# A change to a kernel

A Trainium2 kernel in raw Bass. Each change is traced through the code before it is run; then its result is given, and at the end why.

## The inputs

From the reference program:

~~~python
kernel_name = 'mk_gnn_resnorm_d2_gnn_r8_44e15b'
~~~

The reference program's inputs, by name, type and shape:

~~~text
x: float32 [6250, 128]
src: int32 [100000]
dst: int32 [100000]
edge_type_8: int32 [100000]
L0_gnn_bases: float32 [3, 4, 128, 128]
L0_gnn_comp: float32 [3, 8, 4]
L0_gnn_root: float32 [3, 128, 128]
L0_gnn_bias: float32 [3, 128]
L0_gnn_bn_weight: float32 [2, 128]
L0_gnn_bn_bias: float32 [2, 128]
L1_gnn_W_in: float32 [128, 64]
L1_gnn_b_in: float32 [64]
L1_gnn_W_out: float32 [64, 128]
L1_gnn_b_out: float32 [128]
~~~

## The kernel

This version passes the check below. Parts that the changes do not touch are left out, as marked.

~~~python
from contextlib import ExitStack
import numpy as np
import concourse.bass as bass
from concourse import mybir
ALU = mybir.AluOpType
ACT = mybir.ActivationFunctionType
F32 = mybir.dt.float32
F16 = mybir.dt.float16
BF16 = mybir.dt.bfloat16
I32 = mybir.dt.int32
N, E, D, H = 6250, 100000, 128, 64
R, BASES, LAYERS, HOPS = 8, 4, 3, 3
EPS = 1e-5
BW = 512
NB = -(-N // BW)
NP = NB * BW
NBLK = -(-N // 128)
NROW = NBLK * 128
LAST = N - (NBLK - 1) * 128
EP, EC = 125, 800
assert EP * EC == E
B = 16
Q = B // 2
NG = E // 256 + NB
NT = 2 * NG
NIT = -(-NT // B)
LAST_B = NT - B * (NIT - 1)
CH = 4
NCH = B // CH
LAST_CH = -(-LAST_B // CH)
NCHUNK = NCH * (NIT - 1) + LAST_CH
NTP = CH * NCHUNK
WB = 4
HI = BW // 128
TH = R * HI
DC = 6
DCOLS = DC * NIT * LAYERS
SB = 8
PB = 4
GROUP = 2 * 128
NODST = 1048576.0
NPAIR = R // 2
CROW = 2 * NBLK
CU = 16
CU2 = CU // 2
BY_ACT = 5
SU = 16
SH = SU // 2
EMPTY = 2048
RUNB = -(-NT // 128)
NSI = EC // SU
CUTS = (36, 43, NSI)
PAIR = 2048
# ... lines 54 to 56 left out
def fills(words):
    parts, at = [], 0
    while at < words:
        p = 128 if words - at >= 256 else (words - at) // 2
        per = min(EMPTY, (words - at) // p // 2 * 2)
        parts.append((at, p, per))
        at += p * per
    return parts
def build(nc, x, src, dst, etype, bases, comp, root, bias, bn_w, bn_b, w_in, b_in, w_out, b_out, out):
    with ExitStack() as ctx:
        def sb(name, shape, dt=F32):
            return ctx.enter_context(nc.sbuf_tensor(name, shape, dt))
        def sem(name):
            return ctx.enter_context(nc.semaphore(name))
        def dram(name, shape, dt=F32):
            return nc.dram_tensor(name, shape, dt).ap()
# ... lines 73 to 77 left out
        inv_sqrt_dram = dram("inv_sqrt", (NROW,))
        xT = sb("xT", [128, NP])
        agg = sb("agg", [128, NP])
        cur = sb("cur", [128, NP])
        bufD = sb("bufD", [128, NP])
        bufE = sb("bufE", [128, NP])
# ... lines 84 to 88 left out
        address = {k: sb(f"address_{k}", [EP, EC]) for k in ("dst", "src")}
        bucket = {k: sb(f"bucket_{k}", [128, NTP // 2], I32) for k in ("dst", "src")}
        bucket_pairs = sb("bucket_pairs", [128, NCHUNK], I32)
        moves = sb("moves", [1, 2, NB], I32)
        unsorted = sb("unsorted", [1, 1], I32)
        next_dst = sb("next_dst", [EP, 2], I32)
        weights = sb("weights", [128, R, D])
        bases_sb = sb("bases_sb", [128, BASES, D])
        comp_sb = sb("comp_sb", [128, LAYERS * R * BASES])
        root_sb = sb("root_sb", [128, LAYERS, D])
        bias_sb = sb("bias_sb", [128, LAYERS])
        bn_sb = sb("bn_sb", [128, 2, LAYERS - 1])
        w_in_sb = sb("w_in_sb", [128, H])
        w_out_sb = sb("w_out_sb", [H, D])
        b_in_sb = sb("b_in_sb", [H, 1])
        b_out_sb = sb("b_out_sb", [128, 1])
        iota = sb("iota", [128, BW])
        iota_types = sb("iota_types", [128, 3 * TH])
        iota16 = sb("iota16", [128, R * NBLK], F16)
        iota_group = sb("iota_group", [128, NTP // 2])
        ident = sb("ident", [128, 128])
        ident16 = sb("ident16", [128, 128], BF16)
        ones = sb("ones", [128, 128])
        mean_w = sb("mean_w", [128, 128])
        earlier = sb("earlier", [128, 128])
        zeros16 = sb("zeros16", [128, BW], F16)
        eps = sb("eps", [128, 1])
# ... lines 116 to 125 left out
        def part(buf, at, cols, rows=EP, dt=F32):
            v = buf[0:rows, at:at + cols]
            return v if dt is F32 else v.bitcast(dt)
# ... lines 129 to 141 left out
        AT = 4 * EC + 2 * DCOLS
        DHOT = NBLK + 1 + 128
# ... lines 144 to 153 left out
        HOT = R * NBLK + 128
# ... lines 155 to 158 left out
        AT = NB * 64
# ... lines 160 to 176 left out
        psum = ctx.enter_context(nc.psum_tensor("psum", [128, 8, 512], F32))
        edges_in, params_in, rows_in, bases_in = sem("edges_in"), sem("params_in"), sem("rows_in"), sem("bases_in")
        constants = sem("constants")
        dve_step = sem("dve_step")
# ... lines 181 to 194 left out
        deg_done, deg_out_s, inv_clear, inv_in = sem("deg_done"), sem("deg_out_s"), sem("inv_clear"), sem("inv_in")
        scale_clear, scale_in = sem("scale_clear"), sem("scale_in")
        written = {k: [sem(f"written_{k}{h}") for h in range(2)] for k in ("dst", "src")}
        slots_ready = sem("slots_ready")
        weights_ready = sem("weights_ready")
        table_mm, table_act, table_dve = sem("table_mm"), sem("table_act"), sem("table_dve")
        table_out = [sem(f"table_out{s}") for s in range(4)]
        tables_used = sem("tables_used")
        root_mm, root_kept = sem("root_mm"), sem("root_kept")
        staged = sem("staged")
        gathered = [sem(f"gathered{b}") for b in range(B)]
        sel_ready, summed, added = sem("sel_ready"), sem("summed"), sem("added")
        hot_types, types_turned, types_kept, weight_rows, norms = sem("hot_types"), sem("types_turned"), sem("types_kept"), sem("weight_rows"), sem("norms")
        var_ready, std_ready, affine_ready, act_layer = sem("var_ready"), sem("std_ready"), sem("affine_ready"), sem("act_layer")
        ln_in, ln_mean, ln_centred, ln_square = sem("ln_in"), sem("ln_mean"), sem("ln_centred"), sem("ln_square")
        ln_var, ln_std, ln_out = sem("ln_var"), sem("ln_std"), sem("ln_out")
        proj_mm, proj_kept, hop_scaled = sem("proj_mm"), sem("proj_kept"), sem("hop_scaled")
        hop_turned, hop_kept = sem("hop_turned"), sem("hop_kept")
        hop_out = [sem(f"hop_out{s}") for s in range(8)]
        agg_clear = sem("agg_clear")
        out_mm, out_biased = sem("out_mm"), sem("out_biased")
        out_turned, out_kept = sem("out_turned"), sem("out_kept")
        stored = sem("stored")
        passed = sem("passed")
        chunk = [slice(c * BW, (c + 1) * BW) for c in range(NB)]
        live = [slice(c * BW, min((c + 1) * BW, N)) for c in range(NB)]
        NXT = -(-NBLK // 4)
        HB = 7
        assert NBLK % HB == 0
        NHB = NBLK // HB
        CONVS = LAYERS + HOPS
        CONSTANTS = 14
        EMPTIES = ((edge_rows[E:2 * E, :], 2 * E), (placed["src"], 256 * NT), (placed["dst"], 2 * (128 * NT + E)))
        EMPTY_OUT = 16 * sum(len(fills(words)) for _, words in EMPTIES)
        PARAMS = 5 + LAYERS + 2 * (LAYERS - 1)
        blocks_of = [range(4 * m, min(4 * m + 4, NBLK)) for m in range(NXT)]
        def tiles(k, i, b=0):
            return NT * k + B * i + b
        def groups_of(k, i, q=0):
            return NG * k + Q * i + q
        def chunks(k, i, c=0):
            return NCHUNK * k + NCH * i + c
        def gathers(k, i, b):
            return 16 * ((NIT if b < LAST_B else NIT - 1) * k + i + 1)
        def turn_loop(engine, turn):
            with engine.Fori(0, NIT - 1) as i:
                turn(i, B)
            turn(NIT - 1, LAST_B)
        def apart(engine):
            engine.sem_inc(passed, 1)
        block = ctx.enter_context(nc.Block())
        @block.sync
        def _(sp):
            sp.dma_start(bases_sb[:, :, :], bases[0].rearrange("b i o -> i b o")).then_inc(bases_in, 16)
            sp.dma_start(comp_sb[:, :], comp.rearrange("(a l) r b -> a (l r b)", a=1).to_broadcast([128, LAYERS * R * BASES])).then_inc(bases_in, 16)
            sp.dma_start(dst_i, dst.rearrange("(p c) -> p c", p=EP)).then_inc(edges_in, 16)
            sp.dma_start(type_i, etype.rearrange("(p c) -> p c", p=EP)).then_inc(edges_in, 16)
# ... lines 252 to 255 left out
            sp.dma_start(rows[0:LAST, full, :], x[full * 128:N, :]).then_inc(rows_in, 16)
            sp.wait_ge(empty_set, 2)
            for rows_of, words in EMPTIES:
                for at, p, per in fills(words):
                    sp.dma_start(rows_of.rearrange("n w -> (n w)")[at:at + p * per].rearrange("(p n) -> p n", p=p),
                                 staging[0:p, 0:per]).then_inc(empty_out, 16)
            sp.dma_start(root_sb[:, :, :], root.rearrange("l i o -> i l o")).then_inc(params_in, 16)
            for layer in range(LAYERS):
                sp.dma_start(bias_sb[:, layer:layer + 1], bias[layer].rearrange("(o a) -> o a", a=1)).then_inc(params_in, 16)
            for layer in range(LAYERS - 1):
                sp.dma_start(bn_sb[:, 0, layer:layer + 1], bn_w[layer].rearrange("(o a) -> o a", a=1)).then_inc(params_in, 16)
                sp.dma_start(bn_sb[:, 1, layer:layer + 1], bn_b[layer].rearrange("(o a) -> o a", a=1)).then_inc(params_in, 16)
            sp.dma_start(w_in_sb[:, :], w_in).then_inc(params_in, 16)
            sp.dma_start(w_out_sb[:, :], w_out).then_inc(params_in, 16)
            sp.dma_start(b_in_sb[:, :], b_in.rearrange("(p a) -> p a", a=1)).then_inc(params_in, 16)
            sp.dma_start(b_out_sb[:, :], b_out.rearrange("(p a) -> p a", a=1)).then_inc(params_in, 16)
            def table(layer):
                for nb in range(NBLK):
                    n = NBLK * layer + nb
                    sp.wait_ge(table_act, n + 1)
                    if layer:
                        sp.wait_ge(table_dve, NBLK * (layer - 1) + nb + 1)
                    sp.dma_start(msg_table[nb * 128 * R:(nb + 1) * 128 * R, :].rearrange("(p r) d -> p (r d)", r=R),
                                 table_stage[:, n % 4, :]).then_inc(table_out[n % 4], 16)
            def load_runs(k, runs):
                for j in range(RUNB):
                    p = min(128, NT - j * 128)
                    sp.dma_start(runs[0:p, j, :, :].rearrange("p e w -> p (e w)"),
                                 placed[k][j * 128 * 128:(j * 128 + p) * 128, :].rearrange("(p e) w -> p (e w)", p=p)).then_inc(runs_in, 16)
# ... lines 285 to 305 left out
            for h in range(HI):
                sp.dma_start(inv_count[h:3 * TH:HI, 0:full * 128].rearrange("p (b n) -> p b n", n=128),
                             by_type[:, 0:full * BW].rearrange("a (b n) -> a b n", n=BW)[:, :, h * 128:(h + 1) * 128]).then_inc(inv_in, 16)
            sp.dma_start(inv_count[0:3 * TH:HI, full * 128:(full + 1) * 128], by_type[:, full * BW:NROW]).then_inc(inv_in, 16)
            for layer in range(1, LAYERS):
                sp.wait_ge(weights_ready, layer)
                sp.dma_start(bases_sb[:, :, :], bases[layer].rearrange("b i o -> i b o")).then_inc(bases_in, 16)
                table(layer)
            for h in range(2):
                sp.wait_ge(written["src"][h], 16 * SH * NSI)
            load_runs("src", late_runs)
            sp.wait_ge(deg_done, 1)
            sp.dma_start(inv_sqrt_dram.rearrange("(b n) -> b n", b=NBLK), deg_out).then_inc(deg_out_s, 16)
            sp.wait_ge(scale_clear, 1)
            sp.wait_ge(deg_out_s, 16)
            sp.dma_start(bufE[0:H, 0:NROW], inv_sqrt_dram.rearrange("(a n) -> a n", a=1).to_broadcast([H, NROW])).then_inc(scale_in, 16)
            for hop in range(HOPS):
                for m in range(NHB):
                    n = NHB * hop + m
                    sp.wait_ge(hop_kept, n + 1)
                    sp.dma_start(hop_table[m * HB * 128:(m + 1) * HB * 128, :].rearrange("(b p) d -> p b d", p=128),
                                 hop_stage[:, m, 0:HB * H].rearrange("p (b d) -> p b d", d=H)).then_inc(hop_out[m], 16)
            for m in range(NXT):
                sp.wait_ge(out_kept, m + 1)
                bl = blocks_of[m]
                nfull = sum((b + 1) * 128 <= N for b in bl)
                if nfull:
                    sp.dma_start(out[bl[0] * 128:(bl[0] + nfull) * 128, :].rearrange("(b p) d -> p b d", p=128),
                                 cur[:, m * BW:m * BW + nfull * D].rearrange("p (b d) -> p b d", d=D)).then_inc(stored, 16)
                else:
                    sp.dma_start(out[bl[0] * 128:N, :], cur[0:LAST, m * BW:m * BW + D]).then_inc(stored, 16)
            sp.wait_ge(stored, 16 * NXT)
        @block.gpsimd
        def _(pool):
# ... lines 340 to 347 left out
            g.memset(mean_w[:, :], 1.0 / D).then_inc(constants, 1)
            g.iota(iota[:, :], [[1, BW]], base=0, channel_multiplier=0, allow_small_or_imprecise_dtypes=True).then_inc(constants, 1)
            g.iota(iota16[:, :], [[1, R * NBLK]], base=0, channel_multiplier=0, allow_small_or_imprecise_dtypes=True).then_inc(constants, 1)
            g.iota(iota_group[:, :], [[1, NTP // 2]], base=0, channel_multiplier=0, allow_small_or_imprecise_dtypes=True).then_inc(constants, 1)
            g.iota(iota_types[:, :], [[0, 3], [1, TH]], base=0, channel_multiplier=0, allow_small_or_imprecise_dtypes=True).then_inc(constants, 1)
            pool.wait_ge(constants, 10)
            for m in (ident, ident16):
# ... lines 355 to 359 left out
            def place(k, first, last):
                def turn(i, peeled=False):
                    for h in range(2):
                        if not peeled:
                            pool.wait_ge(written[k][h], 16 * SH * i)
                        here = slice(h * SH, (h + 1) * SH)
                        g.tensor_copy(stage_addr[:, here], address[k][:, bass.ds(SU * i + h * SH, SH)]).then_inc(placing[k], 1)
                        g.tensor_copy(stage_pay[:, here, :], payload[k][:, bass.ds(SU * i + h * SH, SH), :]).then_inc(placing[k], 1)
                        pool.wait_ge(placing[k], 4 * i + 2 * h + 2)
                        apart(pool)
                        for c in range(h * SH, (h + 1) * SH):
                            g.indirect_dma_start(out=placed[k][0:128 * NT, :], out_offset=bass.IndirectOffsetOnAxis(ap=stage_addr[:, c:c + 1], axis=0),
                                                 in_=stage_pay[:, c, :], in_offset=None).then_inc(written[k][h], 16)
# ... lines 373 to 377 left out
            def gather(k):
                table, width = (msg_table, D) if k < LAYERS else (hop_table, H)
                def turn(i, n):
                    for b in range(n):
                        if b % CH == 0:
                            pool.wait_ge(staged, chunks(k, i, b // CH) + 1)
                        pool.wait_ge(summed, tiles(k, i, b) + 1)
                        apart(pool)
                        g.indirect_dma_start(out=msg[:, b, 0:width], out_offset=None, in_=table,
                                             in_offset=bass.IndirectOffsetOnAxis(ap=stage_idx[:, b:b + 1], axis=0)).then_inc(gathered[b], 16)
                turn_loop(pool, turn)
            def squares(n):
                for c in range(NB):
                    at = NB * n + c
                    pool.wait_ge(ln_centred, at + 1)
                    if c >= 4:
                        pool.wait_ge(ln_var, at - 3)
                    g.tensor_tensor(sel[:, c % 4, :], agg[:, chunk[c]], agg[:, chunk[c]], ALU.mult).then_inc(ln_square, 1)
            pool.wait_ge(empty_out, EMPTY_OUT)
            pool.wait_ge(places_ready, 1)
# ... lines 398 to 420 left out
        def _(act):
            a = nc.scalar
            def stage(i, c):
                a.copy(stage_idx[:, c * CH:(c + 1) * CH], slots[:, bass.ds(B * i + c * CH, CH), 0]).then_inc(staged, 1)
            def conv(k):
                if k in (0, LAYERS):
                    act.wait_ge(slots_ready, 1 if k == 0 else 2)
                for c in range(NCH):
                    if k:
                        for b in range(c * CH, (c + 1) * CH):
                            act.wait_ge(gathered[b], gathers(k - 1, NIT - 1 if b < LAST_B else NIT - 2, b))
                    stage(0, c)
                def ahead(i, n):
                    for c in range(n):
                        for b in range(c * CH, (c + 1) * CH):
                            act.wait_ge(gathered[b], gathers(k, i, b))
                        stage(i + 1, c)
                with act.Fori(0, NIT - 2) as i:
                    ahead(i, NCH)
                ahead(NIT - 2, LAST_CH)
            def count_low():
                o = R * NBLK
                act.wait_ge(keys_ready, 1)
                def half(i, h, peeled=False):
                    for u in range(CU2 * h, CU2 * h + BY_ACT):
                        last = a.activation(away[:, u, :], iota16[0:EP, 0:128], ACT.Abs, bias=dst_low[:, bass.ds(CU * i + u, 1)], scale=-1.0)
                    last.then_inc(away_ready, 1)
                    act.wait_ge(away_ready, 2 * i + h + 1)
                    if not peeled:
                        act.wait_ge(counted, CU * i + CU2 * h + BY_ACT - CU)
                    a.activation(hot[:, CU2 * h:CU2 * h + BY_ACT, o:o + 128], away[:, CU2 * h:CU2 * h + BY_ACT, :],
                                 ACT.Relu, bias=ones[0:EP, 0:1], scale=-1.0).then_inc(low_ready, 1)
                for h in range(2):
                    half(0, h, peeled=True)
# ... lines 455 to 457 left out
            def keep_types():
                act.sem_inc(types_kept, WB)
                def keep(i, c):
                    act.wait_ge(types_turned, WB + WB * i + c + 1)
                    act.wait_ge(weight_rows, WB * i + c + 1)
                    a.copy(type_rows[:, c, :], psum[0:3 * TH, 4 + c, :]).then_inc(types_kept, 1)
                with act.Fori(0, NCHUNK // WB) as i:
                    for c in range(WB):
                        keep(i, c)
                for c in range(NCHUNK % WB):
                    keep(NCHUNK // WB, c)
            def table(layer):
                for nb in range(NBLK):
                    n = NBLK * layer + nb
                    act.wait_ge(table_mm, n + 1)
                    if n >= 4:
                        act.wait_ge(table_out[n % 4], 16 * (n // 4))
                    if layer == 0:
                        a.copy(table_stage[:, n % 4, 512:1024], psum[:, 2 * (n % 3) + 1, :])
                    a.copy(table_stage[:, n % 4, 0:512], psum[:, 2 * (n % 3), :]).then_inc(table_act, 1)
            def root_part(layer):
                for c in range(NB):
                    act.wait_ge(root_mm, NB * layer + c + 1)
                    a.activation(agg[:, chunk[c]], psum[:, c % 6, :], ACT.Identity, bias=bias_sb[:, layer:layer + 1]).then_inc(root_kept, 1)
            act.wait_ge(params_in, 16 * PARAMS)
            act.wait_ge(constants, CONSTANTS)
            for m in range(NXT):
                act.wait_ge(x_turned, m + 1)
                w = len(blocks_of[m]) * 128 if m < NXT - 1 else LAST
                a.copy(xT[:, m * BW:m * BW + w], psum[:, m % 4, 0:w]).then_inc(x_kept, 1)
            act.wait_ge(empty_out, EMPTY_OUT)
            table(0)
# ... lines 490 to 494 left out
            for layer in range(LAYERS):
# ... lines 496 to 500 left out
                act.wait_ge(var_ready, layer + 1)
                a.activation(affine[:, 0:1], moments[:, 1:2], ACT.Sqrt, bias=eps[:, 0:1]).then_inc(std_ready, 1)
                act.wait_ge(affine_ready, layer + 1)
                for c in range(NB):
                    a.activation(cur[:, live[c]], agg[:, live[c]], ACT.Relu, bias=affine[:, 3:4], scale=affine[:, 2:3]).then_inc(act_layer, 1)
                table(layer + 1)
                root_part(layer + 1)
            def deviations(n):
                for c in range(NB):
                    at = NB * n + c
                    act.wait_ge(ln_var, at + 1)
                    if c >= 4:
                        act.wait_ge(ln_out, at - 3)
                    a.activation(sel[:, 4 + c % 4, :], psum[:, 4 + c % 4, :], ACT.Sqrt, bias=eps[:, 0:1]).then_inc(ln_std, 1)
            deviations(0)
            for c in range(NB):
                act.wait_ge(proj_mm, c + 1)
                a.activation(cur[0:H, chunk[c]], psum[0:H, c % 4, :], ACT.Identity, bias=b_in_sb[:, 0:1]).then_inc(proj_kept, 1)
            for hop in range(HOPS):
                for m in range(NHB):
                    act.wait_ge(hop_turned, NHB * hop + m + 1)
                    if hop:
                        act.wait_ge(hop_out[m], 16 * hop)
                    a.copy(hop_stage[:, m, 0:HB * H], psum[:, m, 0:HB * H]).then_inc(hop_kept, 1)
                conv(LAYERS + hop)
            for c in range(NB):
                act.wait_ge(out_mm, c + 1)
                a.activation(cur[:, chunk[c]], psum[:, c % 8, :], ACT.Identity, bias=b_out_sb[:, 0:1], scale=1.0 / (HOPS + 1)).then_inc(out_biased, 1)
            deviations(1)
            for m in range(NXT):
                act.wait_ge(out_turned, m + 1)
                w = len(blocks_of[m]) * D
                a.copy(cur[:, m * BW:m * BW + w], psum[:, m % 4, 0:w]).then_inc(out_kept, 1)
        @block.tensor
        def _(pe):
# ... lines 536 to 550 left out
            def edges_before(n):
                pe.wait_ge(hist_ready, n + 1)
                t.matmul(psum[0:EP, 6, 0:NB], earlier[0:EP, 0:EP], hist[:, 0:NB], start=True, stop=True)
                t.matmul(psum[:, 7, 0:NB + 1], ones[0:EP, :], hist[:, :], start=True, stop=True).then_inc(base_ready, 1)
            def count_types():
                def product(low, high, **flags):
                    return t.matmul(psum[:, 4, 0:R * NBLK], low, high, skip_group_check=True, **flags)
                product(zeros16[0:EP, 0:128], zeros16[0:EP, 0:R * NBLK], start=True, stop=False)
                with pe.Fori(0, EC // CU) as i:
                    for u in range(CU):
# ... lines 561 to 563 left out
                        product(hot[:, u, R * NBLK:R * NBLK + 128], hot[:, u, 0:R * NBLK], start=False, stop=False).then_inc(counted, 1)
                product(zeros16[0:EP, 0:128], zeros16[0:EP, 0:R * NBLK], start=False, stop=True).then_inc(counted, 1)
                pe.wait_ge(inv_found, 1)
                for j in range(NPAIR):
# ... lines 568 to 571 left out
                def turn_types(i, c):
                    pe.wait_ge(hot_types, WB * i + c + 1)
                    pe.wait_ge(types_kept, WB * i + c + 1)
                    for j in range(CH):
                        last = t.matmul(psum[0:3 * TH, 4 + c, j * 128:(j + 1) * 128], type_hot[:, c * CH + j, :],
                                        ident16[:, :], start=True, stop=True)
                    last.then_inc(types_turned, 1)
                def spread_weights(i, c):
                    pair = pe.value_load(bucket_pairs[0:1, bass.ds(WB * i + c, 1)], min_val=0, max_val=PAIR * PAIR - 1)
                    columns = (pair & (PAIR - 1), pair >> (PAIR.bit_length() - 1))
                    pe.wait_ge(types_kept, WB + WB * i + c + 1)
                    pe.wait_ge(norms, WB * i + c + 1)
                    apart(pe)
                    for j in range(CH):
                        last = t.matmul(psum[:, c, j * 128:(j + 1) * 128], type_rows[:, c, j * 128:(j + 1) * 128],
                                        inv_count_from[:, bass.ds(columns[j // 2], 128)], start=True, stop=True)
                    last.then_inc(weight_rows, 1)
# ... lines 589 to 601 left out
            def turn_runs(n, runs):
                pe.wait_ge(runs_in, 16 * RUNB * (n + 1))
                for w in range(2):
                    for j in range(RUNB):
                        p = min(128, NT - j * 128)
                        last = t.transpose(psum[:, 2 * w + j // 4, j % 4 * 128:j % 4 * 128 + p], runs[0:p, j, :, w], ident[0:p, 0:p])
                last.then_inc(runs_turned, 1)
# ... lines 609 to 621 left out
            def root_product(layer, source):
                pe.wait_ge(table_act, NBLK * (layer + 1))
                if layer:
                    pe.wait_ge(table_dve, NBLK * layer)
                for c in range(NB):
                    if c >= 6:
                        pe.wait_ge(root_kept, NB * layer + c - 5)
                    t.matmul(psum[:, c % 6, :], root_sb[:, layer, :], source[:, chunk[c]], start=True, stop=True).then_inc(root_mm, 1)
            def degree(block, low, **flags):
                return t.matmul(psum[0:NBLK, 7, 0:128], block, low, skip_group_check=True, **flags)
            def conv(k):
                width = D if k < LAYERS else H
                if k < LAYERS:
                    pe.wait_ge(root_kept, NB * (k + 1))
                def turn(i, n):
                    for b in range(n):
                        pe.wait_ge(sel_ready, tiles(k, i, b) + 1)
                        pe.wait_ge(gathered[b], gathers(k, i, b))
                        if b % 2 == 0:
                            pe.wait_ge(added, groups_of(k, i, b // 2) + 1)
                        t.matmul(psum[0:width, b // 2 % PB, :], msg[:, b, 0:width], sel[:, b % SB, :],
                                 start=b % 2 == 0, stop=b % 2 == 1).then_inc(summed, 1)
                        if k < LAYERS and b < DC:
                            pe.wait_ge(degree_ready, DC * (NIT * k + i) + b + 1)
                            u = degree_hot[:, b, :]
                            degree(u[:, 0:NBLK], u[:, NBLK + 1:NBLK + 129], start=False, stop=False).then_inc(degrees, 1)
                turn_loop(pe, turn)
            def moments_of(n):
                for c in range(NB):
                    at = NB * n + c
                    pe.wait_ge(ln_in, at + 1)
                    if c >= 4:
                        pe.wait_ge(ln_centred, at - 3)
                    t.matmul(psum[:, c % 4, :], mean_w[:, :], agg[:, chunk[c]], start=True, stop=True).then_inc(ln_mean, 1)
                for c in range(NB):
                    at = NB * n + c
                    pe.wait_ge(ln_square, at + 1)
                    if c >= 4:
                        pe.wait_ge(ln_std, at - 3)
                    t.matmul(psum[:, 4 + c % 4, :], mean_w[:, :], sel[:, c % 4, :], start=True, stop=True).then_inc(ln_var, 1)
            pe.wait_ge(x_kept, NXT)
            pe.wait_ge(weights_ready, 1)
# ... lines 664 to 675 left out
            for layer in range(LAYERS):
                conv(layer)
                if layer < LAYERS - 1:
                    pe.wait_ge(weights_ready, layer + 2)
                    table_blocks(layer + 1, cur, 0, NBLK)
                    root_product(layer + 1, cur)
            degree(zeros16[0:EP, 0:NBLK], zeros16[0:EP, 0:128], start=False, stop=True).then_inc(degrees, 1)
            pe.wait_ge(added, PB + groups_of(LAYERS, 0))
            turn_runs(1, late_runs)
            pe.wait_ge(slots_ready, 2)
            moments_of(0)
            for c in range(NB):
                pe.wait_ge(ln_out, c + 1)
                if c >= 4:
                    pe.wait_ge(proj_kept, c - 3)
                t.matmul(psum[0:H, c % 4, :], w_in_sb[:, :], xT[:, chunk[c]], start=True, stop=True).then_inc(proj_mm, 1)
            for hop in range(HOPS):
                for m in range(NHB):
                    pe.wait_ge(hop_scaled, NB * hop + min((m + 1) * HB * 128 - 1, NP - 1) // BW + 1)
                    if m == 0:
                        pe.wait_ge(proj_kept, NB)
                    for j in range(HB):
                        nb = m * HB + j
                        last = t.transpose(psum[:, m, j * H:(j + 1) * H], cur[0:H, nb * 128:(nb + 1) * 128], ident[0:H, 0:H])
                    last.then_inc(hop_turned, 1)
                pe.wait_ge(hop_kept, NHB * (hop + 1))
                conv(LAYERS + hop)
            for c in range(NB):
                pe.wait_ge(hop_scaled, NB * HOPS + c + 1)
                if c >= 8:
                    pe.wait_ge(out_biased, c - 7)
                t.matmul(psum[:, c % 8, :], w_out_sb[:, :], bufD[0:H, chunk[c]], start=True, stop=True).then_inc(out_mm, 1)
            pe.wait_ge(out_biased, NB)
            moments_of(1)
            for m in range(NXT):
                pe.wait_ge(ln_out, NB + m + 1)
                if m >= 4:
                    pe.wait_ge(out_kept, m - 3)
                for j, nb in enumerate(blocks_of[m]):
                    last = t.transpose(psum[:, m % 4, j * 128:(j + 1) * 128], xT[:, nb * 128:(nb + 1) * 128], ident[:, :])
                last.then_inc(out_turned, 1)
        @block.vector
        def _(dve):
            v = nc.vector
            steps = [0]
            def link(ins):
                steps[0] += 1
                ins.then_inc(dve_step, 1)
                dve.wait_ge(dve_step, steps[0])
            def make_weights(layer):
                dve.wait_ge(bases_in, 16 * (layer + 2))
# ... lines 727 to 817 left out
                def rank_link(ins):
                    ranked[0] += 1
                    ins.then_inc(rank_step, 1)
                    dve.wait_ge(rank_step, ranked[0])
# ... lines 822 to 828 left out
            def hot_turn(i, peeled=False):
                for u in range(CU):
                    if not peeled:
                        dve.wait_ge(counted, CU * i + u + 1 - CU)
                    last = v.tensor_scalar(hot[:, u, 0:o], iota16[0:EP, 0:o], type_block[:, bass.ds(CU * i + u, 1)], None, ALU.is_equal)
                    if u % CU2 >= BY_ACT:
                        last = v.tensor_scalar(hot[:, u, o:o + 128], iota16[0:EP, 0:128], dst_low[:, bass.ds(CU * i + u, 1)], None, ALU.is_equal)
                    last.then_inc(hot_ready, 1)
# ... lines 837 to 856 left out
            def keep_slots(k, n):
                dve.wait_ge(runs_turned, n + 1)
                if n == 0:
                    link(v.memset(slots[:, NT:NTP, 0], 0.0))
                    link(v.memset(slots[:, NT:NTP, 1], NODST))
                for h, (lo, hi) in enumerate(((0, BW), (BW, NT))):
                    link(v.tensor_copy(slots[:, lo:hi, 0], psum[:, h, 0:hi - lo]))
                    last = v.scalar_tensor_tensor(out=slots[:, lo:hi, 1].rearrange("p (g t) -> p g t", t=2),
                                                  in0=bucket[k][:, lo // 2:hi // 2].unsqueeze(2).to_broadcast([128, (hi - lo) // 2, 2]),
                                                  scalar=-float(HI), in1=psum[:, 2 + h, 0:hi - lo].rearrange("p (g t) -> p g t", t=2),
                                                  op0=ALU.mult, op1=ALU.add)
                    if h == 0:
                        link(last)
                last.then_inc(slots_ready, 1)
                dve.wait_ge(slots_ready, n + 1)
            def table(layer):
                for nb in range(NBLK):
                    n = NBLK * layer + nb
                    dve.wait_ge(table_mm, n + 1)
                    if n >= 4:
                        dve.wait_ge(table_out[n % 4], 16 * (n // 4))
                    v.tensor_copy(table_stage[:, n % 4, 512:1024], psum[:, 2 * (n % 3) + 1, :]).then_inc(table_dve, 1)
            def conv(k):
                width = D if k < LAYERS else H
                which = "dst" if k < LAYERS else "src"
                if k < LAYERS:
                    for s in range(4):
                        dve.wait_ge(table_out[s], 16 * len(range(s, NBLK * (k + 1), 4)))
                    dve.wait_ge(root_kept, NB * (k + 1))
                else:
                    for m in range(NHB):
                        dve.wait_ge(hop_out[m], 16 * (k - LAYERS + 1))
                def select(i, b):
                    dve.wait_ge(summed, B + tiles(k, i, b) + 1 - SB)
                    column = bass.ds(B * i + b, 1)
                    weight = (norm[:, column], ALU.is_equal, ALU.mult) if k < LAYERS else (None, ALU.is_equal)
                    v.tensor_scalar(sel[:, b % SB, :], iota[:, :], slots[:, column, 1], *weight).then_inc(sel_ready, 1)
                    if k < LAYERS and b < DC:
                        at = DC * (NIT * k + i) + b
                        dve.wait_ge(degrees, at + 1)
                        u = degree_hot[:, b, :]
                        v.tensor_scalar(u[:, 0:NBLK], iota16[0:EP, 0:NBLK], src_block[:, bass.ds(at, 1)], None, ALU.is_equal)
                        v.tensor_scalar(u[:, NBLK + 1:NBLK + 129], iota16[0:EP, 0:128], src_low[:, bass.ds(at, 1)], None,
                                        ALU.is_equal).then_inc(degree_ready, 1)
                def add(i, q, column):
                    dve.wait_ge(summed, B + tiles(k, i) + 2 * q + 2)
                    dve.wait_ge(added, PB + groups_of(k, i, q))
                    at = agg[0:width, bass.ds(column * HI, BW)]
                    v.tensor_tensor(at, at, psum[0:width, q % PB, :], ALU.add).then_inc(added, 1)
                def turn(i, n):
                    columns = []
                    for q in range(n // 2):
                        columns.append(dve.value_load(bucket[which][0:1, bass.ds(Q * i + q, 1)], min_val=0, max_val=(NB - 1) * 128))
                        select(i, 2 * q)
                        select(i, 2 * q + 1)
                        if q >= 2:
                            add(i, q - 2, columns[q - 2])
                    add(i, n // 2 - 2, columns[-2])
                    add(i, n // 2 - 1, columns[-1])
                turn_loop(dve, turn)
                dve.wait_ge(added, PB + groups_of(k + 1, 0))
            def edge_weights():
                def hot_types_of(i, c):
                    dve.wait_ge(types_turned, WB * i + c + 1)
                    v.tensor_tensor(type_hot[:, c * CH:(c + 1) * CH, :],
                                    type_f[:, bass.ds((WB * i + c) * CH, CH)].unsqueeze(2).to_broadcast([128, CH, 3 * TH]),
                                    iota_types[:, :].unsqueeze(1).to_broadcast([128, CH, 3 * TH]), ALU.is_equal).then_inc(hot_types, 1)
                def take(i, c):
                    dve.wait_ge(weight_rows, WB + WB * i + c + 1)
                    dve.wait_ge(norms, WB * i + c + 1)
                    for j in range(CH):
                        at = bass.ds((WB * i + c) * CH + j, 1)
                        last = v.scalar_tensor_tensor(out=unread[:, c * CH + j, :], in0=iota[:, 0:128], scalar=low_f[:, at],
                                                      in1=psum[:, c, j * 128:(j + 1) * 128], op0=ALU.is_equal, op1=ALU.mult,
                                                      accum_out=norm[:, at])
                    last.then_inc(norms, 1)
# ... lines 933 to 946 left out
            def normalise(n, other):
                base = NB * n
                for c in range(NB):
                    if n:
                        dve.wait_ge(out_biased, c + 1)
                    v.tensor_tensor(agg[:, chunk[c]], xT[:, chunk[c]], other[:, chunk[c]], ALU.add).then_inc(ln_in, 1)
                for c in range(NB):
                    dve.wait_ge(ln_mean, base + c + 1)
                    v.tensor_tensor(agg[:, chunk[c]], agg[:, chunk[c]], psum[:, c % 4, :], ALU.subtract).then_inc(ln_centred, 1)
                for c in range(NB):
                    dve.wait_ge(ln_std, base + c + 1)
                    link(v.reciprocal(sel[:, 4 + c % 4, :], sel[:, 4 + c % 4, :]))
                    v.tensor_tensor(xT[:, chunk[c]], agg[:, chunk[c]], sel[:, 4 + c % 4, :], ALU.mult).then_inc(ln_out, 1)
            keep_slots("dst", 0)
            link(v.tensor_copy(type_t, slots[:, :, 0]))
# ... lines 962 to 968 left out
            for layer in range(LAYERS):
# ... lines 970 to 972 left out
                if layer == 0:
                    v.memset(bufE[0:H, NROW:NP], 0.0).then_inc(scale_clear, 1)
                if layer == LAYERS - 1:
                    break
# ... lines 977 to 983 left out
                link(v.tensor_tensor(affine[:, 0:1], moments[:, 0:1], affine[:, 2:3], ALU.mult))
                v.tensor_tensor(affine[:, 3:4], bn_sb[:, 1, layer:layer + 1], affine[:, 0:1], ALU.subtract).then_inc(affine_ready, 1)
                table(layer + 1)
            dve.wait_ge(degrees, DC + DCOLS + 1)
            link(v.tensor_copy(deg_f, psum[0:NBLK, 7, 0:128]))
            v.tensor_scalar(deg_r, deg_f, 1.0, None, ALU.max).then_inc(deg_ready, 1)
            dve.wait_ge(root_ready, 1)
            link(v.reciprocal(deg_r, deg_r))
            v.scalar_tensor_tensor(out=deg_out, in0=deg_f, scalar=0.0, in1=deg_r, op0=ALU.is_gt, op1=ALU.mult).then_inc(deg_done, 1)
            keep_slots("src", 1)
            normalise(0, agg)
            dve.wait_ge(scale_in, 16)
            scale, total, hop_cur = bufE[0:H, :], bufD[0:H, :], cur[0:H, :]
            for c in range(NB):
                dve.wait_ge(proj_kept, c + 1)
                link(v.tensor_copy(total[:, chunk[c]], hop_cur[:, chunk[c]]))
                v.tensor_tensor(hop_cur[:, chunk[c]], hop_cur[:, chunk[c]], scale[:, chunk[c]], ALU.mult).then_inc(hop_scaled, 1)
            for hop in range(HOPS):
                link(v.memset(agg[0:H, :], 0.0))
                conv(LAYERS + hop)
                for c in range(NB):
                    link(v.tensor_tensor(hop_cur[:, chunk[c]], agg[0:H, chunk[c]], scale[:, chunk[c]], ALU.mult))
                    last = v.tensor_tensor(total[:, chunk[c]], total[:, chunk[c]], hop_cur[:, chunk[c]], ALU.add)
                    if hop < HOPS - 1:
                        link(last)
                        last = v.tensor_tensor(hop_cur[:, chunk[c]], hop_cur[:, chunk[c]], scale[:, chunk[c]], ALU.mult)
                    last.then_inc(hop_scaled, 1)
            normalise(1, cur)
_INS = ["x", "src", "dst", "edge_type_8", "L0_gnn_bases", "L0_gnn_comp", "L0_gnn_root", "L0_gnn_bias", "L0_gnn_bn_weight",
        "L0_gnn_bn_bias", "L1_gnn_W_in", "L1_gnn_b_in", "L1_gnn_W_out", "L1_gnn_b_out"]
def kernel(**inputs):
    import concourse.bacc as bacc
    from concourse.bass_utils import run_bass_kernel_spmd
    nc = bacc.Bacc("TRN2", target_bir_lowering=False, num_devices=1)
    arrays, args = {}, []
    for name in _INS:
        a = np.ascontiguousarray(inputs[name])
        arrays[f"in_{name}"] = a
        args.append(nc.dram_tensor(f"in_{name}", a.shape, mybir.dt.from_np(a.dtype), kind="ExternalInput").ap())
    args.append(nc.dram_tensor("out", (N, D), F32, kind="ExternalOutput").ap())
    build(nc, *args)
    return run_bass_kernel_spmd(nc, [arrays], core_ids=[0]).results[0]["out"]
~~~

## The check

Each version is built for the chip and then run in the instruction-level simulator with its race detector on. The run must end, and the outputs must be finite and agree with the reference within bounds. A version can fail by a data race, a semaphore race, a deadlock, NaN or inf, wrong values, a read of memory that it has not written, or a refusal by the build. The simulator fills memory that was never written with NaN and refuses most reads of bytes that still belong to an earlier tile.

## Change 1, to the kernel above

~~~diff
--- before.py
+++ after.py
@@ -98,9 +98,9 @@
         root_sb = sb("root_sb", [128, LAYERS, D])
         bias_sb = sb("bias_sb", [128, LAYERS])
         bn_sb = sb("bn_sb", [128, 2, LAYERS - 1])
-        w_in_sb = sb("w_in_sb", [128, H])
-        w_out_sb = sb("w_out_sb", [H, D])
-        b_in_sb = sb("b_in_sb", [H, 1])
+        w_in_sb = sb("w_in_sb", [128, 2 * H])
+        w_out_sb = sb("w_out_sb", [2 * H, D])
+        b_in_sb = sb("b_in_sb", [2 * H, 1])
         b_out_sb = sb("b_out_sb", [128, 1])
         iota = sb("iota", [128, BW])
         iota_types = sb("iota_types", [128, 3 * TH])
@@ -208,6 +208,7 @@
         var_ready, std_ready, affine_ready, act_layer = sem("var_ready"), sem("std_ready"), sem("affine_ready"), sem("act_layer")
         ln_in, ln_mean, ln_centred, ln_square = sem("ln_in"), sem("ln_mean"), sem("ln_centred"), sem("ln_square")
         ln_var, ln_std, ln_out = sem("ln_var"), sem("ln_std"), sem("ln_out")
+        squares_used, first_kept = sem("squares_used"), sem("first_kept")
         proj_mm, proj_kept, hop_scaled = sem("proj_mm"), sem("proj_kept"), sem("hop_scaled")
         hop_turned, hop_kept = sem("hop_turned"), sem("hop_kept")
         hop_out = [sem(f"hop_out{s}") for s in range(8)]
@@ -226,7 +227,7 @@
         CONSTANTS = 14
         EMPTIES = ((edge_rows[E:2 * E, :], 2 * E), (placed["src"], 256 * NT), (placed["dst"], 2 * (128 * NT + E)))
         EMPTY_OUT = 16 * sum(len(fills(words)) for _, words in EMPTIES)
-        PARAMS = 5 + LAYERS + 2 * (LAYERS - 1)
+        PARAMS = 8 + LAYERS + 2 * (LAYERS - 1)
         blocks_of = [range(4 * m, min(4 * m + 4, NBLK)) for m in range(NXT)]
         def tiles(k, i, b=0):
             return NT * k + B * i + b
@@ -265,9 +266,11 @@
             for layer in range(LAYERS - 1):
                 sp.dma_start(bn_sb[:, 0, layer:layer + 1], bn_w[layer].rearrange("(o a) -> o a", a=1)).then_inc(params_in, 16)
                 sp.dma_start(bn_sb[:, 1, layer:layer + 1], bn_b[layer].rearrange("(o a) -> o a", a=1)).then_inc(params_in, 16)
-            sp.dma_start(w_in_sb[:, :], w_in).then_inc(params_in, 16)
-            sp.dma_start(w_out_sb[:, :], w_out).then_inc(params_in, 16)
-            sp.dma_start(b_in_sb[:, :], b_in.rearrange("(p a) -> p a", a=1)).then_inc(params_in, 16)
+            for half in range(2):
+                here = slice(half * H, (half + 1) * H)
+                sp.dma_start(w_in_sb[:, here], w_in).then_inc(params_in, 16)
+                sp.dma_start(w_out_sb[here, :], w_out).then_inc(params_in, 16)
+                sp.dma_start(b_in_sb[here, :], b_in.rearrange("(p a) -> p a", a=1)).then_inc(params_in, 16)
             sp.dma_start(b_out_sb[:, :], b_out.rearrange("(p a) -> p a", a=1)).then_inc(params_in, 16)
             def table(layer):
                 for nb in range(NBLK):
@@ -318,8 +321,13 @@
             sp.dma_start(inv_sqrt_dram.rearrange("(b n) -> b n", b=NBLK), deg_out).then_inc(deg_out_s, 16)
             sp.wait_ge(scale_clear, 1)
             sp.wait_ge(deg_out_s, 16)
-            sp.dma_start(bufE[0:H, 0:NROW], inv_sqrt_dram.rearrange("(a n) -> a n", a=1).to_broadcast([H, NROW])).then_inc(scale_in, 16)
+            def load_scale():
+                sp.dma_start(bufE[0:H, 0:NROW], inv_sqrt_dram.rearrange("(a n) -> a n", a=1).to_broadcast([H, NROW])).then_inc(scale_in, 16)
+            load_scale()
             for hop in range(HOPS):
+                if hop == HOPS - 1:
+                    sp.wait_ge(squares_used, 1)
+                    load_scale()
                 for m in range(NHB):
                     n = NHB * hop + m
                     sp.wait_ge(hop_kept, n + 1)
@@ -513,9 +521,11 @@
                         act.wait_ge(ln_out, at - 3)
                     a.activation(sel[:, 4 + c % 4, :], psum[:, 4 + c % 4, :], ACT.Sqrt, bias=eps[:, 0:1]).then_inc(ln_std, 1)
             deviations(0)
+            act.wait_ge(deg_out_s, 16)
             for c in range(NB):
                 act.wait_ge(proj_mm, c + 1)
-                a.activation(cur[0:H, chunk[c]], psum[0:H, c % 4, :], ACT.Identity, bias=b_in_sb[:, 0:1]).then_inc(proj_kept, 1)
+                a.activation(cur[0:H, chunk[c]], psum[0:H, c % 4, :], ACT.Identity, bias=b_in_sb[0:H, 0:1]).then_inc(proj_kept, 1)
+                a.activation(bufD[H:2 * H, chunk[c]], psum[H:2 * H, c % 4, :], ACT.Identity, bias=b_in_sb[H:2 * H, 0:1]).then_inc(first_kept, 1)
             for hop in range(HOPS):
                 for m in range(NHB):
                     act.wait_ge(hop_turned, NHB * hop + m + 1)
@@ -687,13 +697,13 @@
             for c in range(NB):
                 pe.wait_ge(ln_out, c + 1)
                 if c >= 4:
-                    pe.wait_ge(proj_kept, c - 3)
-                t.matmul(psum[0:H, c % 4, :], w_in_sb[:, :], xT[:, chunk[c]], start=True, stop=True).then_inc(proj_mm, 1)
+                    pe.wait_ge(first_kept, c - 3)
+                t.matmul(psum[:, c % 4, :], w_in_sb[:, :], xT[:, chunk[c]], start=True, stop=True).then_inc(proj_mm, 1)
             for hop in range(HOPS):
                 for m in range(NHB):
                     pe.wait_ge(hop_scaled, NB * hop + min((m + 1) * HB * 128 - 1, NP - 1) // BW + 1)
-                    if m == 0:
-                        pe.wait_ge(proj_kept, NB)
+                    if hop == 0 and m == 0:
+                        pe.wait_ge(first_kept, NB)
                     for j in range(HB):
                         nb = m * HB + j
                         last = t.transpose(psum[:, m, j * H:(j + 1) * H], cur[0:H, nb * 128:(nb + 1) * 128], ident[0:H, 0:H])
@@ -704,7 +714,7 @@
                 pe.wait_ge(hop_scaled, NB * HOPS + c + 1)
                 if c >= 8:
                     pe.wait_ge(out_biased, c - 7)
-                t.matmul(psum[:, c % 8, :], w_out_sb[:, :], bufD[0:H, chunk[c]], start=True, stop=True).then_inc(out_mm, 1)
+                t.matmul(psum[:, c % 8, :], w_out_sb[:, :], bufD[:, chunk[c]], start=True, stop=True).then_inc(out_mm, 1)
             pe.wait_ge(out_biased, NB)
             moments_of(1)
             for m in range(NXT):
@@ -993,21 +1003,30 @@
             keep_slots("src", 1)
             normalise(0, agg)
             dve.wait_ge(scale_in, 16)
-            scale, total, hop_cur = bufE[0:H, :], bufD[0:H, :], cur[0:H, :]
+            scale, sums, scaled, edge_sums = bufE[0:H, :], bufD[0:H, :], cur[0:H, :], agg[0:H, :]
             for c in range(NB):
                 dve.wait_ge(proj_kept, c + 1)
-                link(v.tensor_copy(total[:, chunk[c]], hop_cur[:, chunk[c]]))
-                v.tensor_tensor(hop_cur[:, chunk[c]], hop_cur[:, chunk[c]], scale[:, chunk[c]], ALU.mult).then_inc(hop_scaled, 1)
+                v.tensor_tensor(scaled[:, chunk[c]], scaled[:, chunk[c]], scale[:, chunk[c]], ALU.mult).then_inc(hop_scaled, 1)
+            dve.wait_ge(hop_scaled, NB)
+            link(v.tensor_tensor(scale, scale, scale, ALU.mult))
             for hop in range(HOPS):
-                link(v.memset(agg[0:H, :], 0.0))
+                link(v.memset(edge_sums, 0.0))
                 conv(LAYERS + hop)
-                for c in range(NB):
-                    link(v.tensor_tensor(hop_cur[:, chunk[c]], agg[0:H, chunk[c]], scale[:, chunk[c]], ALU.mult))
-                    last = v.tensor_tensor(total[:, chunk[c]], total[:, chunk[c]], hop_cur[:, chunk[c]], ALU.add)
-                    if hop < HOPS - 1:
-                        link(last)
-                        last = v.tensor_tensor(hop_cur[:, chunk[c]], hop_cur[:, chunk[c]], scale[:, chunk[c]], ALU.mult)
-                    last.then_inc(hop_scaled, 1)
+                if hop == HOPS - 1:
+                    break
+                for c in range(NB):
+                    v.tensor_tensor(scaled[:, chunk[c]], edge_sums[:, chunk[c]], scale[:, chunk[c]], ALU.mult).then_inc(hop_scaled, 1)
+                if hop == 0:
+                    link(v.tensor_copy(sums, edge_sums))
+                else:
+                    link(v.tensor_tensor(sums, sums, edge_sums, ALU.add))
+                if hop == HOPS - 2:
+                    dve.wait_ge(hop_scaled, NB * HOPS)
+                    dve.sem_inc(squares_used, 1)
+            dve.wait_ge(scale_in, 32)
+            for c in range(NB):
+                link(v.tensor_tensor(sums[:, chunk[c]], sums[:, chunk[c]], edge_sums[:, chunk[c]], ALU.add))
+                v.tensor_tensor(sums[:, chunk[c]], sums[:, chunk[c]], scale[:, chunk[c]], ALU.mult).then_inc(hop_scaled, 1)
             normalise(1, cur)
 _INS = ["x", "src", "dst", "edge_type_8", "L0_gnn_bases", "L0_gnn_comp", "L0_gnn_root", "L0_gnn_bias", "L0_gnn_bn_weight",
         "L0_gnn_bn_bias", "L1_gnn_W_in", "L1_gnn_b_in", "L1_gnn_W_out", "L1_gnn_b_out"]
~~~

### Trace

1. Hunks in order.
 - `w_in_sb` becomes [128, 128], `w_out_sb` [128, 128], `b_in_sb` [128, 1].
 - New semaphores `squares_used` and `first_kept`.
 - `PARAMS` goes from 5 to 8 plus the rest.
 - SP loads each of the three tensors twice, in halves of 64.
 - SP puts the scale load in `load_scale` and repeats it at hop 2 after `squares_used`.
 - ACT waits for `deg_out_s` and adds a second projection activation into `bufD[H:2*H]`, incrementing `first_kept`.
 - PE: the projection writes `psum[:, c % 4, :]`, waits move to `first_kept`, and the output product reads all of `bufD`.
 - DVE: `bufE[0:H]` is squared, `bufD[0:H]` holds sums of edge sums, and the last multiply uses the reloaded scale.

2. Sizes. N = 6250, so NB = 13, NP = 6656, NBLK = 49, NROW = 6272, NHB = 7. Only `w_in_sb` grows per partition, by 256 bytes; the other two gain rows. No total can be formed from the printed lines, and the growth is small.

3. Parameter count. The single loads are root, two each of w_in, w_out and b_in, and b_out: 1 + 6 + 1 = 8. `PARAMS` = 8 + 3 + 4 = 15, which matches the DMAs. `act.wait_ge(params_in, 16 * PARAMS)` therefore covers all of them and can be met. Source and destination shapes agree: [128, 64] into `w_in_sb[:, here]`, [64, 128] into `w_out_sb[here, :]`, [64, 1] into `b_in_sb[here, :]`.

4. Arithmetic. The old code had h0 = projection, cur = h0·s, h = A·s, total = h0 + Σh, next cur = A·s². The new code has scaled = h0·s, then A·s² after `v.tensor_tensor(scale, scale, scale, ALU.mult)`, and sums = A0 + A1 + A2, finally times the reloaded s. The output product contracts 128 rows: rows 0-63 are s·ΣA against w_out, rows 64-127 are h0 against the second copy of w_out. That gives total·w_out, and the factor 1/(HOPS+1) is kept. Where the degree is zero s is 0 and both forms give the same. Columns 6272 to 6655 of the scale are zero from the memset; 0² = 0 and the reload leaves them alone. The values agree apart from fp32 rounding.

5. Projection on PE. The stationary operand is [128, 128], the output 128 partitions by 512 fp32, one bank. Do both readers finish before a bank is rewritten? At c = 4 PE waits for `first_kept` 1. ACT issues the `proj_kept` activation of chunk 0 and then the `first_kept` one; the Trainium skill describes the ScalarE queue as strict FIFO, under PSUM. The kernel also leans on this order: `table_act` on the second `a.copy` covers the first. At c = 12 the wait is 9, chunk 8, the same bank 0. For c = 0..3 the banks were last read by DVE at `ln_centred`; `ln_out` comes later on DVE than all thirteen of those. The new upper rows are covered alike.

6. Operands of the new activation: PSUM 64-127 in, SBUF 64-127 out, bias on 64-127, all fp32. Start partition 64 is legal for these operands and lanes line up.

7. Who else uses `bufD[64:128]` when ACT writes it? The parts laid over the big buffers are left out (lines 116-176), so the location of `deg_out` and `late_runs` is not printed. Ordering by engine: the write needs `proj_mm`, which follows `turn_runs(1, late_runs)` and the last `degree` on PE, and `ln_out` on DVE, hence all earlier DVE reads of edge parts. The outstanding DMA read of `deg_out` into `inv_sqrt_dram`, whether or not it touches these partitions, is met by `act.wait_ge(deg_out_s, 16)`. A 128-partition buffer live during the hops could not have shared `bufD`, because the old code filled `bufD[0:H]` across all columns. This suspicion closes on the printed order.

8. Can that ACT wait hang? SP issues the `deg_out` DMA after `deg_done`, which DVE raises before `keep_slots("src", 1)`. PE's `turn_runs(1)` needs the `late_runs` load, issued earlier on SP. Nothing there depends on the ACT projection, so no cycle forms.

9. First transposes. At hop 0, m = 0 PE waits for `first_kept` 13, so banks 0-3 are free. Banks 4-6 were last read by `deviations(0)`, earlier on ACT. The wait dropped for hops 1 and 2 was on `proj_kept` ≥ 13, which stays true once met. For hop 1, m = 0 the wait is `hop_scaled` 15, after `conv` ended with `dve.wait_ge(added, ...)`, so DVE no longer reads banks 0-3.

10. `hop_scaled` counts: the initial loop 13, hop 0 to 26, hop 1 to 39, then `break` at hop 2, and the final loop to 52. PE waits at hop 2 for at most 26 + 13 = 39, and at the output for 39 + c + 1, up to 52. DVE's own `dve.wait_ge(hop_scaled, NB * HOPS)` is 39, reached at hop 1. All are consistent.

11. Squaring in place. `dve.wait_ge(hop_scaled, NB)` completes the thirteen readers of `scale`; the squaring is linked before any later reader. Both inputs start at partition 0.

12. The reload. SP at hop 2 waits for `squares_used` 1, raised by a sequencer increment. Would that fire early, as the Trainium skill warns under PSUM for an increment on a nop? Here the wait for 39 stands directly before it, and each of those increments belongs to the multiply itself, so all reads of s² have completed. The squaring itself was linked. The DMA therefore has no concurrent reader or writer in `bufE[0:H, 0:6272]`. DVE passed `scale_in` 16 before `squares_used`, so the two DMAs cannot both be filling the first wait, and `dve.wait_ge(scale_in, 32)` needs the full second increment.

13. Could SP and DVE block each other? `squares_used` is raised before `conv(5)`, and that conv needs `hop_out` from SP's hop-2 stores, which follow the reload. The hop-1 stores do not need `squares_used`. There is no cycle.

14. The removed links. In hop 0 the thirteen multiplies reading `edge_sums` carry only `hop_scaled`; then comes `link(v.tensor_copy(sums, edge_sums))`, and then the memset of `edge_sums`. The link waits for the copy, issued after them on a strict FIFO engine. The same reliance appears in `select`, where `degree_ready` on the second `tensor_scalar` covers the first. The memset cannot overtake the reads. In hop 1 the linked add and the wait for 39 cover it directly.

15. `scaled` overwrites `cur[0:H]` after conv; conv began with `hop_out`, which follows `hop_kept` and `hop_turned`, so the transposes have read it.

16. First reads of `bufD`. The lower half is written over all 6656 columns by the hop-0 copy, from `agg` cleared by the memset. The upper half is written for thirteen chunks, and PE waited for `first_kept` 13. In the final loop the add is linked before the multiply, whose `hop_scaled` PE awaits per chunk. `normalise(1, cur)` rewrites `agg` after linked reads.

17. Weighing. No printed line yields a fault. The riskiest access is the ACT write to `bufD[64:128]`, closed by the order through `proj_mm`; next is the scale reload, closed by `squares_used` behind the wait for 39. The residual risk lies in the unprinted overlays. The forecast is a pass.

Verdict before the run: it passes the check (chance of passing: 90 in 100).

### Result

The version passed the check.

## Why change 1 passed

A near version failed with a data race:

~~~text
RaceCondition: Single-core race (core 0)
WRITE(bufE) without proper synchronization with prior op READ(bufE) which is DVE instruction #8062, but this WRITE is only synchronized with DVE instructions through #8061.
Prior Instruction I-10717 : DVE TensorTensor wait:S[proj_kept]>=1 out=[dt.float32@cur_set:[[6656, 64], [1, 512]]] in=[dt.float32@cur_set:[[6656, 64], [1, 512]], dt.float32@bufE_set:[[6656, 64], [1, 512]]] op=AluOpType.mult  update:S[hop_scaled]++1
Current Instruction I-10742 : DVE TensorTensor out=[dt.float32@bufE_set:[[6656, 64], [1, 6656]]] in=[dt.float32@bufE_set:[[6656, 64], [1, 6656]], dt.float32@bufE_set:[[6656, 64], [1, 6656]]] op=AluOpType.mult  update:S[dve_step]++1
~~~

From that version to this one:

~~~diff
--- before.py
+++ after.py
@@ -1008,6 +1008,6 @@
                 dve.wait_ge(proj_kept, c + 1)
                 v.tensor_tensor(scaled[:, chunk[c]], scaled[:, chunk[c]], scale[:, chunk[c]], ALU.mult).then_inc(hop_scaled, 1)
-            v.tensor_tensor(scale, scale, scale, ALU.mult).then_inc(dve_step, 1)
-            steps[0] += 1
+            dve.wait_ge(hop_scaled, NB)
+            link(v.tensor_tensor(scale, scale, scale, ALU.mult))
             for hop in range(HOPS):
                 link(v.memset(edge_sums, 0.0))
~~~

The place most easily broken is the in-place squaring of `scale`. The thirteen multiplies before it read `bufE[0:H]` chunk by chunk and increment only `hop_scaled`. The squaring then overwrites all 6656 columns on the same engine. `dve.wait_ge(hop_scaled, NB)` keeps it right: each of the 13 increments belongs to a multiply, so every read has completed before the write.

The near version lacked that wait. Its message pairs I-10717, the first multiply (`wait:S[proj_kept]>=1`), which reads `bufE`, with I-10742, the squaring that writes it. The write was synchronized with DVE only through #8061, while the read is #8062. The `proj_kept` waits likely carry order only up to earlier DVE work, through `ln_out` and `proj_mm`. The rule comes from the message: being issued later on DVE does not order a write after a read.

That diff also turned a bare `dve_step` increment into `link`, which waits for the squared values. The near version's later `link(v.memset(edge_sums, 0.0))` waits for a count that includes the squaring, so the missing wait in front is what the message shows.

The later overwrite of `scale` by the reload has its own guard: the wait for 39, then `squares_used`. Whether the near version would go wrong on a chip is not run.

The trace in hindsight. The forecast was right. Step 11 decided it: it names the thirteen readers and the wait for 13 that completes them, exactly the pair in the near version's message. Step 12 closes the related DMA overwrite. Recounted: `PARAMS` 15, `hop_scaled` 13, 26, 39 and 52, and hop 1's first transpose wait 15. Step 7 rested partly on left-out overlays in `bufD` and on inference from the old code, and step 8 passes over `root_ready`, whose increment is in left-out lines. The pass settles both for the simulator only. Step 14's use of a later linked instruction to cover earlier reads is also accepted by the checker's pass; nothing here was run on a chip.

To carry over. When a buffer that chunked instructions read is then overwritten in place on the same DVE queue, look for a wait on a semaphore that those readers increment, or on a later completed DVE instruction, or for an explicit drain; issue order alone does not satisfy the race detector.
